# A change to a kernel

A Trainium2 kernel in raw Bass. Each change is traced through the code before it is run; then its result is given, and at the end why.

## The inputs

From the reference program:

~~~python
kernel_name = 'mk_macaron_d2_jaxref_r8_f25a0c'
~~~

The reference program's inputs, by name, type and shape:

~~~text
L0_attn_x: float32 [2, 1024, 128]
L0_attn_A_param: float32 [128]
L0_attn_B_vec: float32 [128]
L0_attn_C_vec: float32 [128]
L0_attn_D_vec: float32 [128]
L0_attn_W_proj: float32 [128, 128]
L0_attn_b_proj: float32 [128]
L0_attn_gamma: float32 [128]
L0_attn_beta: float32 [128]
L0_ffn_router_w: float32 [128, 16]
L0_ffn_router_b: float32 [16]
L0_ffn_gate_up_proj: float32 [16, 128, 256]
L0_ffn_gate_up_bias: float32 [16, 256]
L0_ffn_down_proj: float32 [16, 128, 128]
L0_ffn_down_bias: float32 [16, 128]
L1_attn_Wq: float32 [128, 128]
L1_attn_Wk: float32 [128, 128]
L1_attn_Wv: float32 [128, 128]
L1_attn_Wo: float32 [128, 128]
L1_attn_W_down_kv: float32 [128, 32]
L1_attn_W_up_k: float32 [32, 128]
L1_attn_W_up_v: float32 [32, 128]
L1_ffn_base_w: float32 [128, 128]
L1_ffn_base_b: float32 [128]
L1_ffn_gate_w: float32 [10, 128]
L1_ffn_lora_A: float32 [8, 16, 128]
L1_ffn_lora_B: float32 [8, 128, 16]
~~~

## The kernel

This version passes the check below. Parts that the changes do not touch are left out, as marked.

~~~python
import numpy as np
import concourse.bass as bass
from concourse import mybir
from contextlib import ExitStack
F32 = mybir.dt.float32
F32R = mybir.dt.float32r
ALU = mybir.AluOpType
ACT = mybir.ActivationFunctionType
AX = mybir.AxisListType
D = 128
NB, L = 2, 1024
T = NB * L
CH = 512
NC = T // CH
TPC = CH // 128
# ... lines 16 to 23 left out
H, HD = 16, 8
LAT = 32
G4, HG = 4, 4
KB = L // 128
QC = L // CH
SCALE = float(np.float32(1.0) / (np.sqrt(np.float32(D)) + np.float32(1e-8)))
CLAMP = 1.0e4
# ... lines 31 to 36 stand in the diff
UP_ON_ACT = (6, 24, 28, 38, 47, 59, 60, 70, 76, 86, 87, 92, 96, 104, 108)
BASE = {"in": (-14, -10, 2, 9), "ssm": (20, 34, 50, 66)}
# ... lines 39 to 60 left out
STAGES = {
# ... lines 62 to 69 left out
ONCE = {"ffn1a": {"first": 11, "second": 12}}
ORDERS = {
# ... lines 72 to 94 left out
def build(nc, io):
    ctx = ExitStack()
    with ctx:
        def sb(name, shape, dt=F32):
            return ctx.enter_context(nc.sbuf_tensor(name, shape, dt))
# ... lines 100 to 103 left out
        xn_parts = sb("xn_parts", [D, 2, T], F32R)
        xn_hi, xn_lo = xn_parts[:, 0, :], xn_parts[:, 1, :]
        ident = sb("ident", [128, 128])
        raw_w = sb("raw_w", [128, E0 * 3 * D])
# ... lines 108 to 151 left out
        glu = sb("glu", [128, 2, CH])
        up = sb("up", [128, 2, CH])
# ... lines 154 to 171 left out
        grow = sb("grow", [128, 2, L])
        k_decay = sb("k_decay", [128, 2, KB])
        fix = sb("fix", [128, 128])
        minus_one = sb("minus_one", [1, 128])
        half_one = sb("half_one", [1, 1])
        w0_parts = [w[:].rearrange("p e w d -> p (e w d)").rearrange("p (n i t) -> p n i t", n=3, i=2)
                    for w in (w0_hi, w0_lo)]
        q_stack = [w0_parts[g // 2][:, g % 2] for g in range(G4)]
        k_stack = [w0_parts[0][:, 2], sel0_all[:].rearrange("p e m -> p (e m)").rearrange("p (i t) -> p i t", i=2),
                   w0_parts[1][:, 2], score_all[:].rearrange("p (i t) -> p i t", i=2)]
# ... lines 182 to 194 stand in the diff
            at = CH * (c % QC)
            return score_all[:, at:at + CH], score_all[:, L + at:L + at + CH]
        gen_small = sb("gen_small", [128, 3])
# ... lines 198 to 204 stand in the diff
        flat = raw_w[:, E0 * 3 * D - NP * 2 * CH:]
        gen_s, gen_pt, gen_decays = flat[:, 0:L], flat[:, L:2 * L], flat[:, 2 * L:4 * L - 128]
# ... lines 207 to 213 stand in the diff
        T1, T2, LG, ST = (0, 1), 2, 5, 7
        Z, EW, OUT1 = 6, 3, 4
        G, U, S, O = 0, 1, (2, 3), 4
        SIDE_T1, SIDE_T2, SIDE = 5, 6, 7
        names = """x_loaded0 x_loaded1 x_loaded2 x_loaded3
# ... lines 219 to 228 left out
            z_ready z_copied ew_ready zs_ready zs_hi_ready zs_lo_ready out1_ready fin_ready out_copied
            cast_loaded prep_loaded stack0_loaded stack1_loaded stack2_loaded stack3_loaded
# ... lines 231 to 240 stand in the diff
        block = ctx.enter_context(nc.Block())
        def chunk(c):
            return slice(c * CH, (c + 1) * CH)
# ... lines 244 to 251 left out
        def side(engine, slot, chains, single={}):
# ... lines 253 to 260 left out
        def skewed(phase, engine, ops, once={}):
            stage, order, at = STAGES[phase], ORDERS[phase][engine], ONCE.get(phase, {})
            for step in range(NC + max(stage.values())):
                for name in once:
                    if at[name] == step:
                        once[name]()
                for name in order:
# ... lines 268 to 290 stand in the diff
        LATER = [(w_down[:], "w_down"), (w_up[:], "w_up"),
                 (grow[:], "grow"), (k_decay[:], "k_decay"), (fix[:], "fix")]
        @block.sync
        def _(sp):
            x_rows = io["x"].rearrange("(n p) d -> p n d", p=128)
            sp.dma_start(ident[:], io["ident"]).then_inc(s["ident_loaded"], 16)
# ... lines 297 to 301 left out
            for g in range(4):
                es = slice(per * g, per * (g + 1))
                sp.dma_start(raw[:, es, 0:2, :], io["gate_up"][:, es]).then_inc(s[f"w_loaded{g}"], 16)
                sp.dma_start(raw[:, es, 2, :], io["down"][:, es]).then_inc(s[f"w_loaded{g}"], 16)
            sp.dma_start(raw_s, io["squares"]).then_inc(s["squares_loaded"], 16)
            for dst, name in LATER:
                sp.dma_start(dst, io[name]).then_inc(s["prep_loaded"], 16)
            def stack(g, to, part, slots, at):
                rows = slice(H * HD // G4 * g, H * HD // G4 * (g + 1))
                for slot in slots:
# ... lines 312 to 335 stand in the diff
                sp.dma_start(out_rows[:, TPC * c:TPC * (c + 1), :], x_tok[:, TPC * c:TPC * (c + 1), :])\
                  .then_inc(s["out_stored"], 16)
            sp.wait_ge(s["out_stored"], 16 * NC)
        @block.gpsimd
        def _(pool):
# ... lines 341 to 368 left out
            def ssm_y_z(c):
                b = c % 2
                hi = L - 1 - c * CH % L
# ... lines 372 to 396 left out
            def split_squares(half):
                at = slice(4 * half, 4 * (half + 1))
# ... lines 399 to 401 left out
            def expert_lo(j):
# ... lines 403 to 405 left out
                pool.tensor_tensor(act_lo[:, j % NACT, :], act[:, j % NACT, :], act_hi[:, j % NACT, :].bitcast(F32),
                                   ALU.subtract).then_inc(s["lo_ready"], 1)
# ... lines 408 to 415 left out
            for slot in range(FIRST_SLOT, JOBS):
                side("pool", slot, chains, single)
# ... lines 418 to 427 stand in the diff
            for dst, name in SMALL:
                eng.dma_start(dst, io[name]).then_inc(s["small_loaded"], 16)
            def split_small():
# ... lines 431 to 434 left out
                eng.activation(db_hi[:], raw_db[:], ACT.Copy).then_inc(s["small_hi_ready"], 1)
# ... lines 436 to 523 left out
            def lora_hi(r, c):
# ... lines 525 to 528 left out
                eng.activation(act_hi[:, k % 2, :], act[:, k % 2, :], ACT.Copy).then_inc(s["zs_hi_ready"], 1)
            def keys_values(c):
                eng.wait_ge(s["kv_ready"], c + 1)
                if c >= 2:
                    eng.wait_ge(s["lat_ready"], c - 1)
                eng.activation(kv_f(c), bank[:, attn_banks(c)[1], :], ACT.Copy).then_inc(s["kv_copied"], 1)
# ... lines 535 to 541 stand in the diff
                eng.wait_ge(s["q_decayed"], 2 * c + 2)
                if c == 0:
                    eng.wait_ge(s["proj_ready"], NC)
                for i in range(2):
# ... lines 546 to 551 stand in the diff
                eng.activation(squares(c)[1], bank[:, attn_banks(c)[3], :], ACT.Square).then_inc(s["k_sq_ready"], 1)
            def key_hi(c):
                if c == 0:
                    eng.wait_ge(s["y_ready"], NC)
                for i in range(2):
                    eng.wait_ge(s["k_decayed"], 2 * c + i + 1)
# ... lines 558 to 564 stand in the diff
                keys_values(c)
                query_squares(c)
                query_hi(c)
            def attn_second(c):
                latents(c)
# ... lines 570 to 627 stand in the diff
                        eng.wait_ge(s["gen_neg"], n + 1)
                        eng.activation(gen_s, gen_s, ACT.Exp, bias=tops[:, b, 1:2],
                                       accum_out=tops[:, b, 2:3]).then_inc(s["gen_probs"], 1)
                        eng.wait_ge(s["gen_t"], n + 1)
                        eng.activation(gen_pt, bank[:, 2:4, :].rearrange("p a q -> p (a q)"), ACT.Copy)\
                           .then_inc(s["gen_tc"], 1)
# ... lines 634 to 663 left out
        def _(eng):
# ... lines 665 to 867 left out
            def query_decay(c):
                eng.wait_ge(s["q_ready"], c + 1)
                if c == 0:
                    eng.wait_ge(s["prep_loaded"], 16 * len(LATER))
                for i in range(2):
                    eng.scalar_tensor_tensor(out=q_f[:, i, :], in0=bank[:, attn_banks(c)[0], :], scalar=SCALE,
                                             in1=grow[:, 1 - i, place(c)], op0=ALU.mult, op1=ALU.mult)\
                        .then_inc(s["q_decayed"], 1)
            def query_lo(c):
                if c == 0:
                    eng.wait_ge(s["out1_ready"], NC)
                for i in range(2):
                    eng.wait_ge(s["q_hi_ready"], 2 * c + i + 1)
                    eng.tensor_tensor(q_lo[:, i, place(c)], q_f[:, i, :], q_hi[:, i, place(c)].bitcast(F32),
                                      ALU.subtract).then_inc(s["q_lo_ready"], 1)
            def key_decay(c):
                eng.wait_ge(s["k_sq_ready"], c + 1)
                for i in range(2):
                    eng.tensor_tensor(k_f[:, i, :], bank[:, attn_banks(c)[3], :], grow[:, i, place(c)], ALU.mult)\
                        .then_inc(s["k_decayed"], 1)
            def key_lo(c):
                eng.wait_ge(s["q_ready"], c + 1)
                for i in range(2):
                    eng.wait_ge(s["k_hi_ready"], 2 * c + i + 1)
                    eng.tensor_tensor(xn_parts[:, i, chunk(c)], k_f[:, i, :], k_hi[:, i, place(c)].bitcast(F32),
                                      ALU.subtract).then_inc(s["k_lo_ready"], 1)
            def maxima(c):
                b = c // QC
                eng.wait_ge(s["norms_ready"], c + 1)
                for i in range(2):
                    last = eng.reduce_max(head_max[:, b, i, c % QC:c % QC + 1], bank[:, attn_banks(c)[2 * i], :],
                                          axis=AX.X)
                last.then_inc(s["maxes_ready"], 1)
            def attn_first(c):
                query_decay(c)
                query_lo(c)
            def attn_second(c):
# ... lines 905 to 972 stand in the diff
                    with eng.Fori(0, KB) as qb:
                        eng.tensor_copy(gen_k, k_stack[g][:, 0, :].bitcast(F32))
# ... lines 975 to 981 stand in the diff
                            eng.wait_ge(s["gen_scored"], n + 1)
                            eng.scalar_tensor_tensor(out=gen_s, in0=bank[:, 0:2, :].rearrange("p a q -> p (a q)"),
                                                     scalar=gen_unscale, in1=grow[:, 1, :],
                                                     op0=ALU.mult, op1=ALU.mult).then_inc(s["gen_unscaled"], 1)
# ... lines 986 to 992 left out
                            eng.reduce_max(tops[:, b, 0:1], gen_s, axis=AX.X).then_inc(s["gen_max"], 1)
# ... lines 994 to 997 left out
                            eng.reciprocal(gen_recip, tops[:, b, 2:3]).then_inc(s["gen_recip"], 1)
                            eng.wait_ge(s["gen_recip"], n + 1)
                            eng.tensor_scalar(gen_heads[:, HD * j:HD * (j + 1)], bank[:, 4, 0:HD], gen_recip,
                                              None, ALU.mult).then_inc(s["gen_out"], 1)
                        eng.wait_ge(s["gen_out"], ((G4 * b + g) * KB + qb + 1) * HG)
# ... lines 1003 to 1008 stand in the diff
                    eng.tensor_tensor(xn_lo[:, chunk(c)], bank[:, heads_bank(c), :], xn_hi[:, chunk(c)].bitcast(F32),
                                      ALU.subtract).then_inc(s["ao_lo_ready"], 1)
            def attn_out(b):
                for c in range(QC * b, QC * (b + 1)):
                    eng.wait_ge(s["attn_out"], c + 1)
# ... lines 1014 to 1032 stand in the diff
            eng.memset(sel0_all[:].bitcast(F32), 0.0)
            eng.memset(score_all[:].bitcast(F32), 0.0).then_inc(s["pads_ready"], 1)
# ... lines 1035 to 1054 left out
        def _(pe):
# ... lines 1056 to 1176 left out
            def lora_front(r, c):
                k = (r - 2) * NC + c
                at = chunk(c)
# ... lines 1180 to 1188 left out
            def lora_back(r, c):
                k = (r - 2) * NC + c
                at = chunk(c)
# ... lines 1192 to 1204 left out
            def keys_values(c):
                at, out = chunk(c), bank[:, attn_banks(c)[1], :]
                pe.wait_ge(s["xn_ready"], nth_hi(LN_ATTN, c))
                if c == 0:
# ... lines 1209 to 1226 stand in the diff
                pe.wait_ge(s["lat_copied"], c + 1)
                pe.matmul(bank[:, attn_banks(c)[3], :], w_up[:, 0, :], lat_f(c), start=True, stop=True)\
                  .then_inc(s["k_ready"], 1)
            def values_in(c):
                for t in range(TPC):
                    last = pe.matmul(bank[:, attn_banks(c)[1], 128 * t:128 * (t + 1)],
                                     lat_f(c)[:, 128 * t:128 * (t + 1)], w_up[:, 1, :], start=True, stop=True)
                last.then_inc(s["v_ready"], 1)
# ... lines 1235 to 1240 stand in the diff
            def attn_first(c):
                keys_values(c)
                queries(c)
            def attn_second(c):
                latents(c)
# ... lines 1246 to 1281 stand in the diff
                                j = 2 * hp + a
                                rows = slice(32 * j, 32 * (j + 1))
                                last = pe.matmul(bank[:, 2 * (u % 3) + a, first:end],
# ... lines 1285 to 1325 stand in the diff
                    for j in range(HG):
                        n = (G4 * KB * b + block_of_queries) * HG + j
                        rows = slice(32 * j, 32 * (j + 1))
# ... lines 1329 to 1333 left out
                        for kb in range(KB):
                            last = pe.transpose(bank[:, 2 + kb // 4, 128 * (kb % 4):128 * (kb % 4 + 1)],
                                                gen_s[:, 128 * kb:128 * (kb + 1)], ident[:])
                        last.then_inc(s["gen_t"], 1)
                        pe.wait_ge(s["gen_tc"], n + 1)
                        for kb in range(KB):
# ... lines 1340 to 1350 stand in the diff
                                            ident[:])
                    last.then_inc(s["ao_t_ready"], 1)
            def attn_out(b):
                for c in range(QC * b, QC * (b + 1)):
                    pe.wait_ge(s["ao_lo_ready"], c + 1)
# ... lines 1356 to 1372 stand in the diff
                for b in range(NB):
                    attn_out(b)
# ... lines 1375 to 1395 left out
            def turn_back(c):
# ... lines 1397 to 1399 left out
                for t in range(TPC):
                    at = slice(c * CH + 128 * t, c * CH + 128 * (t + 1))
# ... lines 1402 to 1404 left out
def position_tables():
    t = np.arange(L, dtype=np.float64)
    side = np.array([-1.0, 1.0])
    grow = np.exp(-DECAY * side[:, None] * (t - L // 2))
# ... lines 1409 to 1451 left out
    arrays, io = {}, {}
# ... lines 1453 to 1455 left out
        io[name] = nc.dram_tensor(f"in_{name}", v.shape, mybir.dt.from_np(v.dtype), kind="ExternalInput").ap()
# ... lines 1457 to 1460 left out
~~~

## The check

Each version is built for the chip and then run in the instruction-level simulator with its race detector on. The run must end, and the outputs must be finite and agree with the reference within bounds. A version can fail by a data race, a semaphore race, a deadlock, NaN or inf, wrong values, a read of memory that it has not written, or a refusal by the build. The simulator fills memory that was never written with NaN and refuses most reads of bytes that still belong to an earlier tile.

## Change 1, to the kernel above

~~~diff
--- before.py
+++ after.py
@@ -31,6 +31,7 @@
 DECAY = 0.01 * 0.01
 VW = HD + 1
 NP = 4
+LATE_FIRST, LATE_STEP = 33, 8
 SAFE_BOUND = 40.0
 WQ, WK, WV, WO = 4, 5, 6, 7
 JOBS = 2 * NC * E0
@@ -182,13 +183,20 @@
         q_hi = gelu_parts[:].rearrange("p (i c) t -> p i (c t)", i=2)
         q_lo = act_parts[:, 0:4, :].rearrange("p (i c) t -> p i (c t)", i=2)
         k_hi = early[:].bitcast(F32R)
-        values = raw_w[:, 0:KB * H * VW].rearrange("p (k h v) -> p k h v", k=KB, h=H)
+        values = [v.rearrange("p (k h v) -> p k h v", k=KB, h=H)
+                  for v in (raw_w[:, 0:KB * H * VW], act[:].rearrange("p n t -> p (n t)")[:, 0:KB * H * VW])]
         probs = raw_w[:, E0 * 3 * D - NP * 2 * CH:].rearrange("p (n t) -> p n t", n=NP)
         q_f, k_f = glu_s, up
         def kv_f(c):
             return glu[:, c % 2, :]
         def lat_f(c):
             return tmp[0:LAT, c % 2, :]
+        def raw_of(parts, c):
+            return parts[:, c - QC, :]
+        def late_f(i):
+            return glu[:, i % 2, :]
+        def late(i):
+            return i % 2, QC + i // 2 % QC
         def place(c):
             return slice(c % QC * CH, (c % QC + 1) * CH)
         def squares(c):
@@ -198,7 +206,9 @@
         head_max = sb("head_max", [128, NB, 2, QC])
         tops = sb("tops", [128, NB, 3])
         bound = sb("bound", [1, NB, 2])
-        small_scores = sb("small_scores", [1, NB], mybir.dt.int32)
+        top_bound = sb("top_bound", [1, 1])
+        small_scores = sb("small_scores", [1, 1], mybir.dt.int32)
+        spare1 = sb("spare1", [1, 1])
         minus_c = sb("minus_c", [128, NB])
         out_t = resid
         out_recip = sb("out_recip", [128, TPC, HG])
@@ -207,7 +217,7 @@
         gen_k = act_hi[:, 0:2, :].rearrange("p a t -> p (a t)")
         gen_q = act_hi[:, 2, 0:128]
         gen_v = tmp[:].rearrange("p a t -> p (a t)")[:, 0:KB * HG * VW].rearrange("p (k h v) -> p k h v", k=KB, h=HG)
-        gen_decay = up[:].rearrange("p a t -> p (a t)")
+        gen_decay = glu[:].rearrange("p a t -> p (a t)")
         gen_heads = tmp[:, 1, CH - HG * HD:]
         gen_unscale, gen_recip, gen_spare = gen_small[:, 0:1], gen_small[:, 1:2], gen_small[:, 2:3]
         bank = ctx.enter_context(nc.psum_tensor("bank", [128, 8, CH], F32))
@@ -231,10 +241,8 @@
             kv_ready q_ready q_sq_ready q_decayed k_decayed kv_copied lat_ready lat_copied k_ready v_ready k_sq_ready
             k_hi_ready k_lo_ready v_copied q_hi_ready q_lo_ready norms_ready maxes_ready tops_ready
             tops_row bound_step bound_ready sqrt_ready minus_c_ready flag_ready neg_ready
-            ao_ready ao_t_ready ao_hi_ready ao_lo_ready attn_out""".split()
-        names += [f"{n}{b}" for b in range(NB) for n in
-                  ("scored", "fixed", "exped", "pv_done", "ot_copied", "ot_ready",
-                   "recip_ready", "normed")]
+            q_raw k_raw group_done max_ready ao_ready ao_t_ready ao_hi_ready ao_lo_ready attn_out""".split()
+        names += "scored fixed exped pv_done ot_copied ot_ready recip_ready normed".split()
         names += """gen_staged gen_scored gen_unscaled gen_clipped gen_decayed gen_max gen_neg gen_probs
             gen_t gen_tc gen_pv gen_recip gen_out gen_table""".split()
         s = {n: sem(n) for n in names}
@@ -268,23 +276,22 @@
                     if 0 <= step - stage[name] < NC:
                         ops[name](step - stage[name])
         def attn_banks(c):
-            return ((4, 5, 6, 7), (0, 1, 2, 3), (4, 5, 2, 3), (0, 1, 6, 7))[c]
+            return ((4, 5, 6, 7), (0, 1, 2, 3))[c % QC]
         def heads_bank(c):
             return c
         def out_bank(c):
             return 4 + c
-        def bound_bank(b):
-            return attn_banks(QC * b)[3]
+        BOUND = attn_banks(QC)[3]
         UNITS = G4 * QC * KB * 2
         def unit(u):
             i = u // 2 % KB
-            return u // (4 * KB), u // (2 * KB) % QC, i // 2 + i % 2 * (KB // 2), u % 2
+            return u // (4 * KB) % G4, u // (2 * KB) % QC, i // 2 + i % 2 * (KB // 2), u % 2
         def fixes(u):
             g, qc, kb, hp = unit(u)
             return 2 * (CH // 128) * (u // (2 * KB)) + 2 * (kb % (CH // 128)) + hp + 1
         SLOTS = 4
         def stacks_in(g, b):
-            return 16 * 2 * SLOTS * (QC if g == 0 else 1) * (b + 1)
+            return 16 * 2 * SLOTS * (b + (QC if g == 0 else 1))
         SMALL = [(raw_r[:, 0:E0], "router_w"), (raw_r[:, E0:E0 + E1], "gate_w"),
                  (router_b[:], "router_b"), (raw_db[0:E0, :], "down_bias"), (raw_db[E0:2 * E0, :], "down_bias"),
                  (b_gate[:], "b_gate"), (b_up[:], "b_up"), (vecs[:], "vecs")]
@@ -312,24 +319,29 @@
                     sp.dma_start(to[slot:128:SLOTS, :, at].bitcast(F32), part[rows].bitcast(F32))\
                       .then_inc(s[f"stack{g}_loaded"], 16)
             sp.wait_ge(s["down_done"], JOBS)
-            for b in range(NB):
-                if b >= 1:
-                    sp.wait_ge(s["ao_ready"], b)
-                for c in range(QC * b, QC * (b + 1)):
-                    sp.wait_ge(s["q_hi_ready"], 2 * c + 2)
-                    stack(0, q_stack[0], q_hi[:, :, place(c)], (0, 1), place(c))
-                    sp.wait_ge(s["q_lo_ready"], 2 * c + 2)
-                    stack(0, q_stack[0], q_lo[:, :, place(c)], (2, 3), place(c))
-                    sp.wait_ge(s["k_hi_ready"], 2 * c + 2)
-                    stack(0, k_stack[0], k_hi[:, :, place(c)], (0, 2), place(c))
-                    sp.wait_ge(s["k_lo_ready"], 2 * c + 2)
-                    stack(0, k_stack[0], xn_parts[:, :, chunk(c)], (1, 3), place(c))
-                sp.wait_ge(s["norms_ready"], QC * (b + 1))
-                for g in range(1, G4):
-                    stack(g, q_stack[g], q_hi, (0, 1), slice(0, L))
-                    stack(g, q_stack[g], q_lo, (2, 3), slice(0, L))
-                    stack(g, k_stack[g], k_hi, (0, 2), slice(0, L))
-                    stack(g, k_stack[g], xn_parts[:, :, L * b:L * (b + 1)], (1, 3), slice(0, L))
+            for c in range(QC):
+                sp.wait_ge(s["q_hi_ready"], 2 * c + 2)
+                stack(0, q_stack[0], q_hi[:, :, place(c)], (0, 1), place(c))
+                sp.wait_ge(s["q_lo_ready"], 2 * c + 2)
+                stack(0, q_stack[0], q_lo[:, :, place(c)], (2, 3), place(c))
+                sp.wait_ge(s["k_hi_ready"], 2 * c + 2)
+                stack(0, k_stack[0], k_hi[:, :, place(c)], (0, 2), place(c))
+                sp.wait_ge(s["k_lo_ready"], 2 * c + 2)
+                stack(0, k_stack[0], xn_parts[:, :, chunk(c)], (1, 3), place(c))
+            def whole_stack(g, b):
+                stack(g, q_stack[g], q_hi, (0, 1), slice(0, L))
+                stack(g, q_stack[g], q_lo, (2, 3), slice(0, L))
+                stack(g, k_stack[g], k_hi, (0, 2), slice(0, L))
+                stack(g, k_stack[g], xn_parts[:, :, L * b:L * (b + 1)], (1, 3), slice(0, L))
+            for g in range(1, G4):
+                if g == G4 - 1:
+                    sp.wait_ge(s["norms_ready"], NC)
+                whole_stack(g, 0)
+            for name in ("q_hi_ready", "q_lo_ready", "k_hi_ready", "k_lo_ready"):
+                sp.wait_ge(s[name], 2 * NC)
+            for g in range(G4):
+                sp.wait_ge(s["group_done"], g + 1)
+                whole_stack(g, 1)
             out_rows = io["out"].rearrange("(n p) d -> p n d", p=128)
             for c in range(NC):
                 sp.wait_ge(s["out_copied"], c + 1)
@@ -418,10 +430,19 @@
                 if slot >= 0:
                     expert_lo(slot)
             skewed("ffn1a", "pool", {"norm": lambda c: norm(LN_FFN1A, c), "b_norm": lambda c: norm(LN_ATTN, c)})
-            for b in range(NB):
-                pool.wait_ge(s["bound_ready"], b + 1)
-                pool.tensor_tensor(bound[:, b, 1:2], bound[:, b, 0:1], half_one[:], ALU.pow)\
-                    .then_inc(s["sqrt_ready"], 1)
+            pool.wait_ge(s["bound_ready"], 1)
+            pool.tensor_tensor(bound[:, :, 1], bound[:, :, 0], half_one[:, :].to_broadcast([1, NB]), ALU.pow)\
+                .then_inc(s["sqrt_ready"], 1)
+            def late_hi(i):
+                side, c = late(i)
+                part, whole, done = ((q_hi, "q_decayed", "q_hi_ready") if i < 2 * QC else
+                                     (k_hi, "k_decayed", "k_hi_ready"))
+                pool.wait_ge(s[whole], 2 * c + side + 1)
+                pool.tensor_scalar(part[:, side, place(c)], late_f(i), 1.0, None, ALU.mult).then_inc(s[done], 1)
+            for g in range(G4):
+                pool.wait_ge(s[f"stack{g}_loaded"], stacks_in(g, 0))
+            for i in range(4 * QC):
+                late_hi(i)
             skewed("ffn1b", "pool", {"norm": lambda c: norm(LN_FFN1B, c)})
         @block.scalar
         def _(eng):
@@ -535,7 +556,9 @@
             def query_squares(c):
                 if c >= 2:
                     eng.wait_ge(s["norms_ready"], c - 1)
-                eng.wait_ge(s["q_decayed"], 2 * c + 2)
+                    eng.wait_ge(s["q_raw"], c - 1)
+                else:
+                    eng.wait_ge(s["q_decayed"], 2 * c + 2)
                 eng.activation(squares(c)[0], bank[:, attn_banks(c)[0], :], ACT.Square, scale=SCALE)\
                    .then_inc(s["q_sq_ready"], 1)
             def query_hi(c):
@@ -546,6 +569,8 @@
                     eng.activation(q_hi[:, i, place(c)], q_f[:, i, :], ACT.Copy).then_inc(s["q_hi_ready"], 1)
             def latents(c):
                 eng.wait_ge(s["lat_ready"], c + 1)
+                if c >= 2:
+                    eng.wait_ge(s["v_ready"], c - 1)
                 eng.activation(lat_f(c), bank[0:LAT, attn_banks(c)[2], :], ACT.Copy).then_inc(s["lat_copied"], 1)
             def key_squares(c):
                 eng.wait_ge(s["k_ready"], c + 1)
@@ -558,7 +583,7 @@
                     eng.activation(k_hi[:, i, place(c)], k_f[:, i, :], ACT.Copy).then_inc(s["k_hi_ready"], 1)
             def values_out(c):
                 eng.wait_ge(s["v_ready"], c + 1)
-                eng.activation(values[:, TPC * (c % QC):TPC * (c % QC + 1), :, 0:HD],
+                eng.activation(values[c // QC][:, TPC * (c % QC):TPC * (c % QC + 1), :, 0:HD],
                                bank[:, attn_banks(c)[1], :].rearrange("p (t h d) -> p t h d", t=TPC, h=H), ACT.Copy)\
                    .then_inc(s["v_copied"], 1)
             def attn_first(c):
@@ -570,58 +595,56 @@
                 key_squares(c)
                 key_hi(c)
                 values_out(c)
-            def attn_pair(c, d):
-                keys_values(c)
-                query_squares(c)
-                latents(c)
-                query_hi(c)
-                keys_values(d)
-                key_squares(c)
-                key_hi(c)
-                query_squares(d)
-                latents(d)
-                query_hi(d)
-                values_out(c)
-                key_squares(d)
-                key_hi(d)
-                values_out(d)
-            def attn_fast(b):
-                for u in range(UNITS):
+            def attn_rest():
+                attn_first(1)
+                latents(1)
+                keys_values(2)
+                key_squares(1)
+                key_hi(1)
+                values_out(1)
+                query_squares(2)
+                latents(2)
+                keys_values(3)
+                key_squares(2)
+                values_out(2)
+                query_squares(3)
+                latents(3)
+                key_squares(3)
+                values_out(3)
+            def attn_fast():
+                for u in range(NB * UNITS):
                     g, qc, kb, hp = unit(u)
+                    b = u // UNITS
                     if kb // (CH // 128) == qc:
-                        eng.wait_ge(s[f"fixed{b}"], fixes(u))
+                        eng.wait_ge(s["fixed"], fixes(u))
                     else:
-                        eng.wait_ge(s[f"scored{b}"], u + 1)
+                        eng.wait_ge(s["scored"], u + 1)
                     if u >= NP:
-                        eng.wait_ge(s[f"pv_done{b}"], (u - NP) // 2 + 1)
+                        eng.wait_ge(s["pv_done"], (u - NP) // 2 + 1)
                     pair = bank[:, 2 * (u % 3):2 * (u % 3) + 2, :].rearrange("p a q -> p (a q)")
                     eng.activation(probs[:, u % NP, :], pair, ACT.Exp, bias=minus_c[:, b:b + 1])\
-                       .then_inc(s[f"exped{b}"], 1)
+                       .then_inc(s["exped"], 1)
             def attn_heads(b):
                 for c in range(QC * b, QC * (b + 1)):
                     eng.wait_ge(s["ao_t_ready"], c + 1)
                     eng.activation(xn_hi[:, chunk(c)], bank[:, heads_bank(c), :], ACT.Copy)\
                        .then_inc(s["ao_hi_ready"], 1)
             def attention():
-                attn_first(1)
-                attn_second(1)
-                for b in range(NB):
-                    if b >= 1:
-                        attn_pair(QC * b, QC * b + 1)
-                    eng.wait_ge(s["neg_ready"], b + 1)
-                    eng.activation(minus_c[:, b:b + 1], bank[:, bound_bank(b), 0:1], ACT.Copy)\
-                       .then_inc(s["minus_c_ready"], 1)
-                    eng.wait_ge(s["minus_c_ready"], b + 1)
-                    eng.wait_ge(s["flag_ready"], b + 1)
-                    fast = eng.value_load(small_scores[0:1, b:b + 1], min_val=0, max_val=1)
-                    with eng.If(fast):
-                        attn_fast(b)
-                    with eng.Else():
+                attn_rest()
+                eng.wait_ge(s["neg_ready"], 1)
+                eng.activation(minus_c[:], bank[:, BOUND, 0:NB], ACT.Copy).then_inc(s["minus_c_ready"], 1)
+                eng.wait_ge(s["minus_c_ready"], 1)
+                eng.wait_ge(s["flag_ready"], 1)
+                fast = eng.value_load(small_scores[0:1, 0:1], min_val=0, max_val=1)
+                with eng.If(fast):
+                    attn_fast()
+                with eng.Else():
+                    eng.dma_start(gen_decays, io["decay"]).then_inc(s["gen_table"], 16)
+                    for b in range(NB):
                         attn_general(b)
                 for b in range(NB):
                     attn_heads(b)
             def attn_general(b):
-                eng.dma_start(gen_decays, io["decay"]).then_inc(s["gen_table"], 16)
                 with eng.Fori(0, G4 * KB) as block_of_queries:
                     for j in range(HG):
                         n = (G4 * KB * b + block_of_queries) * HG + j
@@ -905,68 +928,104 @@
                 key_decay(c)
                 key_lo(c)
                 maxima(c)
-            def attn_pair(c, d):
-                query_decay(c)
-                query_lo(c)
-                key_decay(c)
-                key_lo(c)
-                query_decay(d)
-                query_lo(d)
-                maxima(c)
-                key_decay(d)
-                key_lo(d)
-                maxima(d)
-            def attn_bound(b):
-                eng.wait_ge(s["maxes_ready"], QC * (b + 1))
-                eng.tensor_reduce(tops[:, b, 0:2], head_max[:, b], axis=AX.X, op=ALU.max)\
-                    .then_inc(s["bound_step"], 1)
-                eng.wait_ge(s["bound_step"], b + 1)
-                eng.tensor_tensor(tops[:, b, 2:3], tops[:, b, 0:1], tops[:, b, 1:2], ALU.mult)\
+            def query_raw(c):
+                eng.wait_ge(s["q_ready"], c + 1)
+                eng.tensor_copy(raw_of(q_f, c), bank[:, attn_banks(c)[0], :]).then_inc(s["q_raw"], 1)
+            def key_raw(c):
+                eng.wait_ge(s["k_sq_ready"], c + 1)
+                eng.tensor_copy(raw_of(k_f, c), bank[:, attn_banks(c)[3], :]).then_inc(s["k_raw"], 1)
+            def attn_rest():
+                query_decay(1)
+                query_lo(1)
+                key_decay(1)
+                key_lo(1)
+                query_raw(2)
+                maxima(1)
+                key_raw(2)
+                query_raw(3)
+                maxima(2)
+                key_raw(3)
+                maxima(3)
+            def late_decay(i):
+                side, c = late(i)
+                if i == 0:
+                    eng.wait_ge(s["lat_ready"], NC)
+                if i < 2 * QC:
+                    eng.scalar_tensor_tensor(out=late_f(i), in0=raw_of(q_f, c), scalar=SCALE,
+                                             in1=grow[:, 1 - side, place(c)], op0=ALU.mult, op1=ALU.mult)\
+                        .then_inc(s["q_decayed"], 1)
+                else:
+                    eng.tensor_tensor(late_f(i), raw_of(k_f, c), grow[:, side, place(c)], ALU.mult)\
+                        .then_inc(s["k_decayed"], 1)
+            def late_lo(i):
+                side, c = late(i)
+                if i == 0:
+                    for g in range(G4):
+                        eng.wait_ge(s[f"stack{g}_loaded"], stacks_in(g, 0))
+                if i < 2 * QC:
+                    hi, lo, ready, done = q_hi, q_lo[:, side, place(c)], "q_hi_ready", "q_lo_ready"
+                else:
+                    hi, lo, ready, done = k_hi, xn_parts[:, side, chunk(c)], "k_hi_ready", "k_lo_ready"
+                eng.wait_ge(s[ready], 2 * c + side + 1)
+                eng.tensor_tensor(lo, late_f(i), hi[:, side, place(c)].bitcast(F32), ALU.subtract)\
+                    .then_inc(s[done], 1)
+            def attn_bound():
+                eng.wait_ge(s["maxes_ready"], NC)
+                eng.tensor_reduce(tops[:, :, 0:2], head_max[:], axis=AX.X, op=ALU.max).then_inc(s["bound_step"], 1)
+                eng.wait_ge(s["bound_step"], 1)
+                eng.tensor_tensor(tops[:, :, 2:3], tops[:, :, 0:1], tops[:, :, 1:2], ALU.mult)\
                     .then_inc(s["tops_ready"], 1)
-                eng.wait_ge(s["tops_row"], b + 1)
-                eng.reduce_max(bound[:, b, 0:1], bank[0:1, bound_bank(b), 0:128], axis=AX.X)\
-                    .then_inc(s["bound_ready"], 1)
-                eng.wait_ge(s["bound_ready"], b + 1)
-                eng.tensor_scalar(small_scores[:, b:b + 1], bound[:, b, 0:1], SAFE_BOUND ** 2, None, ALU.is_le)\
+                eng.wait_ge(s["tops_row"], 1)
+                eng.reduce_max(bound[:, :, 0], bank[0:1, BOUND, 0:NB * 128].rearrange("p (b t) -> p b t", b=NB),
+                               axis=AX.X).then_inc(s["bound_ready"], 1)
+                eng.reduce_max(top_bound[:], bank[0:1, BOUND, 0:NB * 128], axis=AX.X).then_inc(s["max_ready"], 1)
+                eng.wait_ge(s["max_ready"], 1)
+                eng.tensor_scalar(small_scores[:], top_bound[:], SAFE_BOUND ** 2, None, ALU.is_le)\
                     .then_inc(s["flag_ready"], 1)
-                eng.wait_ge(s["flag_ready"], b + 1)
-            def attn_fast(b):
+                eng.wait_ge(s["flag_ready"], 1)
+            def attn_fast():
                 def take_out(n):
-                    g, qc = n // QC, n % QC
                     o = 6 + n % 2
-                    eng.wait_ge(s[f"pv_done{b}"], KB * (n + 1))
+                    eng.wait_ge(s["pv_done"], KB * (n + 1))
                     if n >= 2:
-                        eng.wait_ge(s[f"ot_ready{b}"], n - 1)
-                    eng.tensor_copy(out_t[:, n % 2, :], bank[:, o, :]).then_inc(s[f"ot_copied{b}"], 1)
+                        eng.wait_ge(s["ot_ready"], n - 1)
+                    eng.tensor_copy(out_t[:, n % 2, :], bank[:, o, :]).then_inc(s["ot_copied"], 1)
                 def normalize(n):
-                    g, qc = n // QC, n % QC
+                    b, g, qc = n // (QC * G4), n // QC % G4, n % QC
                     rows = bank[:, 6 + n % 2, :].rearrange("p (t j m) -> p t j m", t=TPC, j=HG)
-                    eng.wait_ge(s[f"ot_ready{b}"], n + 1)
-                    eng.reciprocal(out_recip[:], rows[:, :, :, HD]).then_inc(s[f"recip_ready{b}"], 1)
-                    eng.wait_ge(s[f"recip_ready{b}"], n + 1)
+                    eng.wait_ge(s["ot_ready"], n + 1)
+                    eng.reciprocal(out_recip[:], rows[:, :, :, HD]).then_inc(s["recip_ready"], 1)
+                    eng.wait_ge(s["recip_ready"], n + 1)
                     at = KB * b + TPC * qc
                     place = x_tok[:, at:at + TPC, HG * HD * g:HG * HD * (g + 1)]
                     ins = eng.tensor_tensor(place.rearrange("p t (j d) -> p t j d", j=HG), rows[:, :, :, 0:HD],
                                             out_recip[:, :, :, None].to_broadcast([128, TPC, HG, HD]), ALU.mult)
-                    ins.then_inc(s[f"normed{b}"], 1)
-                for u in range(UNITS):
+                    ins.then_inc(s["normed"], 1)
+                for u in range(NB * UNITS):
                     g, qc, kb, hp = unit(u)
                     if kb // (CH // 128) == qc:
                         i = kb % (CH // 128)
                         turned = fix[:, None, :].to_broadcast([128, 2, 128])
                         pair = bank[:, 2 * (u % 3):2 * (u % 3) + 2, 128 * i:128 * (i + 1)]
-                        eng.wait_ge(s[f"scored{b}"], u + 1)
+                        eng.wait_ge(s["scored"], u + 1)
                         eng.tensor_tensor(pair, pair, turned, ALU.mult)\
-                            .then_inc(s[f"fixed{b}"], 1)
+                            .then_inc(s["fixed"], 1)
+                    if 0 < u <= UNITS and u % (UNITS // G4) == 0:
+                        eng.memset(spare1[:], 0.0).then_inc(s["group_done"], 1)
+                    i, at = (u - LATE_FIRST) // LATE_STEP, (u - LATE_FIRST) % LATE_STEP
+                    if at == 0 and 1 <= i <= 4 * QC:
+                        late_lo(i - 1)
+                    if at == 0 and 0 <= i < 4 * QC:
+                        late_decay(i)
                     n = u // (2 * KB)
                     if u % (2 * KB) == 5 and n > 0:
                         take_out(n - 1)
                     if u % (2 * KB) == 13 and n > 0:
                         normalize(n - 1)
-                take_out(G4 * QC - 1)
-                normalize(G4 * QC - 1)
+                take_out(NB * G4 * QC - 1)
+                normalize(NB * G4 * QC - 1)
             def attn_general(b):
-                eng.wait_ge(s["gen_table"], 16 * (b + 1))
+                eng.wait_ge(s["gen_table"], 16)
                 for g in range(G4):
                     eng.wait_ge(s[f"stack{g}_loaded"], stacks_in(g, b))
                 for g in range(G4):
@@ -975,7 +1034,7 @@
                         eng.tensor_copy(gen_q, q_stack[g][:, 0, bass.ds(128 * qb, 128)].bitcast(F32))
                         eng.tensor_copy(gen_unscale, k_decay[:, 0, bass.ds(qb, 1)])
                         eng.tensor_copy(gen_decay, gen_decays[:, bass.ds(L - 128 - 128 * qb, L)])
-                        eng.tensor_copy(gen_v, values[:, :, HG * g:HG * (g + 1), :])\
+                        eng.tensor_copy(gen_v, values[b][:, :, HG * g:HG * (g + 1), :])\
                             .then_inc(s["gen_staged"], 1)
                         for j in range(HG):
                             n = ((G4 * b + g) * KB + qb) * HG + j
@@ -1003,6 +1062,8 @@
                         eng.tensor_copy(gen_spare, gen_recip)
                         eng.tensor_copy(x_tok[:, bass.ds(KB * b + qb, 1), HG * HD * g:HG * HD * (g + 1)]
                                         .rearrange("p a d -> p (a d)"), gen_heads)
+                    if b == 0:
+                        eng.memset(spare1[:], 0.0).then_inc(s["group_done"], 1)
             def attn_heads(b):
                 for c in range(QC * b, QC * (b + 1)):
                     eng.wait_ge(s["ao_hi_ready"], c + 1)
@@ -1014,19 +1075,20 @@
                     eng.tensor_tensor(x[:, chunk(c)], bank[:, out_bank(c), :], x[:, chunk(c)], ALU.add)\
                         .then_inc(s["x_ready"], 1)
             def attention():
-                eng.memset(values[:, :, :, HD:VW], 1.0)
-                attn_first(1)
-                attn_second(1)
                 for b in range(NB):
-                    if b >= 1:
-                        attn_pair(QC * b, QC * b + 1)
-                    attn_bound(b)
-                    fast = eng.value_load(small_scores[0:1, b:b + 1], min_val=0, max_val=1)
-                    with eng.If(fast):
-                        attn_fast(b)
-                    with eng.Else():
-                        attn_general(b)
-                    eng.memset(tops[:, b, 0:1], 0.0).then_inc(s["ao_ready"], 1)
+                    eng.memset(values[b][:, :, :, HD:VW], 1.0)
+                attn_rest()
+                attn_bound()
+                fast = eng.value_load(small_scores[0:1, 0:1], min_val=0, max_val=1)
+                with eng.If(fast):
+                    attn_fast()
+                with eng.Else():
+                    attn_general(0)
+                    for i in range(4 * QC):
+                        late_decay(i)
+                        late_lo(i)
+                    attn_general(1)
+                eng.memset(tops[:, 0, 0:1], 0.0).then_inc(s["ao_ready"], 1)
                 for b in range(NB):
                     attn_heads(b)
                     attn_out(b)
@@ -1209,18 +1271,20 @@
                     pe.wait_ge(s["x_ready"], nth(X_FFN1A, NC - 1))
                 elif c == 1:
                     pe.wait_ge(s["xn_ready"], nth_hi(LN_ATTN, NC - 1))
+                else:
+                    pe.wait_ge(s["v_copied"], c - 1)
                 split_matmul(out, sq_hi[:, WK, :], sq_lo[:, WK, :], xn_hi[:, at], xn_lo[:, at], True, False)
                 split_matmul(out, sq_hi[:, WV, :], sq_lo[:, WV, :], xn_hi[:, at], xn_lo[:, at], False, True)\
                     .then_inc(s["kv_ready"], 1)
             def queries(c):
                 at = chunk(c)
+                if c >= 2:
+                    pe.wait_ge(s["maxes_ready"], c - 1)
                 split_matmul(bank[:, attn_banks(c)[0], :], sq_hi[:, WQ, :], sq_lo[:, WQ, :], xn_hi[:, at], xn_lo[:, at],
                              True, True).then_inc(s["q_ready"], 1)
             def latents(c):
                 pe.wait_ge(s["prep_loaded"], 16 * len(LATER))
                 pe.wait_ge(s["kv_copied"], c + 1)
-                if c == QC + 1:
-                    pe.wait_ge(s["ao_ready"], 1)
                 pe.matmul(bank[0:LAT, attn_banks(c)[2], :], w_down[:], kv_f(c), start=True, stop=True)\
                   .then_inc(s["lat_ready"], 1)
             def keys(c):
@@ -1235,6 +1299,10 @@
             def norms(c):
                 pe.wait_ge(s["q_sq_ready"], c + 1)
                 pe.wait_ge(s["k_sq_ready"], c + 1)
+                if c >= 2:
+                    pe.wait_ge(s["q_raw"], c - 1)
+                else:
+                    pe.wait_ge(s["q_decayed"], 2 * c + 2)
                 pe.matmul(bank[:, attn_banks(c)[0], :], same_head[:], squares(c)[0], start=True, stop=True)
                 pe.matmul(bank[:, attn_banks(c)[2], :], same_head[:], squares(c)[1], start=True, stop=True)\
                   .then_inc(s["norms_ready"], 1)
@@ -1246,36 +1314,46 @@
                 keys(c)
                 values_in(c)
                 norms(c)
-            def attn_pair(c, d):
-                latents(c)
-                keys_values(d)
-                keys(c)
-                values_in(c)
-                queries(d)
-                latents(d)
-                norms(c)
-                keys(d)
-                values_in(d)
-                norms(d)
-            def attn_bound(b):
-                pe.wait_ge(s["tops_ready"], b + 1)
-                pe.wait_ge(s["k_decayed"], 2 * QC * (b + 1))
-                pe.transpose(bank[0:1, bound_bank(b), 0:128], tops[:, b, 2:3], ident[:]).then_inc(s["tops_row"], 1)
-            def attn_spread(b):
-                pe.wait_ge(s["sqrt_ready"], b + 1)
-                pe.wait_ge(s["flag_ready"], b + 1)
-                pe.matmul(bank[:, bound_bank(b), 0:1], minus_one[:], bound[:, b, 1:2], start=True, stop=True)\
+            def attn_rest():
+                attn_first(1)
+                latents(1)
+                keys_values(2)
+                keys(1)
+                values_in(1)
+                queries(2)
+                latents(2)
+                norms(1)
+                keys_values(3)
+                keys(2)
+                values_in(2)
+                queries(3)
+                latents(3)
+                norms(2)
+                keys(3)
+                values_in(3)
+                norms(3)
+            def attn_bound():
+                pe.wait_ge(s["tops_ready"], 1)
+                pe.wait_ge(s["k_raw"], NC - QC)
+                for b in range(NB):
+                    last = pe.transpose(bank[0:1, BOUND, 128 * b:128 * (b + 1)], tops[:, b, 2:3], ident[:])
+                last.then_inc(s["tops_row"], 1)
+            def attn_spread():
+                pe.wait_ge(s["sqrt_ready"], 1)
+                pe.wait_ge(s["flag_ready"], 1)
+                pe.matmul(bank[:, BOUND, 0:NB], minus_one[:], bound[:, :, 1], start=True, stop=True)\
                   .then_inc(s["neg_ready"], 1)
-                pe.wait_ge(s["v_copied"], QC * (b + 1))
-                pe.wait_ge(s["minus_c_ready"], b + 1)
-            def attn_fast(b):
+                pe.wait_ge(s["v_copied"], NC)
+                pe.wait_ge(s["minus_c_ready"], 1)
+            def attn_fast():
                 def scores(u):
                     g, qc, kb, hp = unit(u)
+                    b = u // UNITS
                     if u % (UNITS // G4) == 0:
                         pe.wait_ge(s[f"stack{g}_loaded"], stacks_in(g, b))
                     before = min(max(128 * kb - CH * qc, 0), CH)
                     if u >= 3:
-                        pe.wait_ge(s[f"exped{b}"], u - 2)
+                        pe.wait_ge(s["exped"], u - 2)
                     for side, first, end in ((1, 0, before), (0, before, CH)):
                         for a in range(2):
                             if first < end:
@@ -1285,41 +1363,37 @@
                                                  k_stack[g][rows, side, 128 * kb:128 * (kb + 1)],
                                                  q_stack[g][rows, side, CH * qc + first:CH * qc + end],
                                                  start=True, stop=True, tile_position=(32 * j, 0))
-                    last.then_inc(s[f"scored{b}"], 1)
+                    last.then_inc(s["scored"], 1)
                 def weigh(t):
                     n, i = t // KB, t % KB
                     g, _, kb, _ = unit(2 * t)
+                    b = 2 * t // UNITS
                     if i == 0 and n >= 2:
-                        pe.wait_ge(s[f"normed{b}"], n - 1)
+                        pe.wait_ge(s["normed"], n - 1)
                     for j in range(HG):
                         u = 2 * t + j // 2
-                        pe.wait_ge(s[f"exped{b}"], u + 1)
-                        last = pe.matmul(bank[32 * j:32 * j + VW, 6 + n % 2, :], values[:, kb, HG * g + j, :],
+                        pe.wait_ge(s["exped"], u + 1)
+                        last = pe.matmul(bank[32 * j:32 * j + VW, 6 + n % 2, :], values[b][:, kb, HG * g + j, :],
                                          probs[:, u % NP, CH * (j % 2):CH * (j % 2 + 1)],
                                          start=i == 0, stop=i == KB - 1, tile_position=(0, 32 * j))
-                    last.then_inc(s[f"pv_done{b}"], 1)
+                    last.then_inc(s["pv_done"], 1)
                 def turn(n):
-                    pe.wait_ge(s[f"ot_copied{b}"], n + 1)
+                    pe.wait_ge(s["ot_copied"], n + 1)
                     for t in range(TPC):
                         last = pe.transpose(bank[:, 6 + n % 2, 128 * t:128 * (t + 1)],
                                             out_t[:, n % 2, 128 * t:128 * (t + 1)], ident[:])
-                    last.then_inc(s[f"ot_ready{b}"], 1)
-                steps = UNITS // 2
+                    last.then_inc(s["ot_ready"], 1)
+                steps = NB * UNITS // 2
                 for t in range(steps + 2):
                     if t < steps:
                         scores(2 * t)
-                    if t == steps and b + 1 < NB:
-                        pe.wait_ge(s[f"exped{b}"], UNITS - 2)
-                        keys_values(QC * (b + 1))
                     if t >= 2:
                         weigh(t - 2)
                     if t < steps:
                         scores(2 * t + 1)
                     if t % KB == 5 and t >= KB:
                         turn(t // KB - 1)
-                if b + 1 < NB:
-                    queries(QC * (b + 1))
-                turn(G4 * QC - 1)
+                turn(NB * G4 * QC - 1)
             def attn_general(b):
                 with pe.Fori(0, G4 * KB) as block_of_queries:
                     pe.wait_ge(s["gen_staged"], G4 * KB * b + block_of_queries + 1)
@@ -1340,11 +1414,8 @@
                             last = pe.matmul(bank[:, 4, 0:HD], gen_pt[:, 128 * kb:128 * (kb + 1)],
                                              gen_v[:, kb, j, 0:HD], start=kb == 0, stop=kb == KB - 1)
                         last.then_inc(s["gen_pv"], 1)
-                if b + 1 < NB:
-                    pe.wait_ge(s["ao_ready"], b + 1)
-                    attn_first(QC * (b + 1))
             def attn_heads(b):
-                pe.wait_ge(s["ao_ready"], b + 1)
+                pe.wait_ge(s["ao_ready"], 1)
                 for c in range(QC * b, QC * (b + 1)):
                     for t in range(TPC):
                         last = pe.transpose(bank[:, heads_bank(c), 128 * t:128 * (t + 1)], x_tok[:, TPC * c + t, :],
@@ -1356,17 +1427,14 @@
                     split_matmul(bank[:, out_bank(c), :], sq_hi[:, WO, :], sq_lo[:, WO, :], xn_hi[:, chunk(c)],
                                  xn_lo[:, chunk(c)], True, True).then_inc(s["attn_out"], 1)
             def attention():
-                attn_first(1)
-                attn_second(1)
-                for b in range(NB):
-                    if b >= 1:
-                        attn_pair(QC * b, QC * b + 1)
-                    attn_bound(b)
-                    attn_spread(b)
-                    fast = pe.value_load(small_scores[0:1, b:b + 1], min_val=0, max_val=1)
-                    with pe.If(fast):
-                        attn_fast(b)
-                    with pe.Else():
+                attn_rest()
+                attn_bound()
+                attn_spread()
+                fast = pe.value_load(small_scores[0:1, 0:1], min_val=0, max_val=1)
+                with pe.If(fast):
+                    attn_fast()
+                with pe.Else():
+                    for b in range(NB):
                         attn_general(b)
                 for b in range(NB):
                     attn_heads(b)
~~~

### Trace

1. Hunks in order.
 - Constants: `LATE_FIRST, LATE_STEP = 33, 8`.
 - Views: `values` becomes two buffers (`raw_w`, `act`). `raw_of`, `late_f` (in `glu`) and `late` are new.
 - Tiles: `top_bound` and `spare1` are new. `small_scores` is one word. `gen_decay` moves from `up` to `glu`.
 - Semaphores: `q_raw`, `k_raw`, `group_done`, `max_ready` are added, and eight per-batch pairs merge.
 - `attn_banks(c % QC)`, `BOUND`, `unit` with `% G4`, `stacks_in`.
 - SP: batch-1 stacks go out per group after `group_done`.
 - Pool: one `pow`, then `late_hi`.
 - Scalar, Vector and PE: `attn_rest` over chunks 1 to 3, one bound, one 256-unit fast loop, one branch.

2. PE banks in `attn_rest`. Chunks 0 and 2 use 4 to 7; chunks 1 and 3 use 0 to 3.
 - `keys_values(2)` writes bank 5 after `v_copied >= 1`, so `values_out(0)` has read it. `keys_values(3)` waits for 2 on bank 1.
 - `queries(2)` writes bank 4 after `maxes_ready >= 1`. `maxima(0)` comes after `key_decay(0)` on Vector, so banks 4, 6 and 7 are free for `queries`, `latents` and `keys` of chunk 2. `queries(3)` waits for 2 and frees 0, 2 and 3.
 - `norms(2)` overwrites banks 4 and 6. It waits `q_sq_ready` 3 and `q_raw` 1, the two readers of bank 4. `keys(2)` had waited `lat_copied` 3 for bank 6. `norms(3)` waits `q_raw` 2.

 Could two engines meet in one bank? Scalar squares bank 4 after `q_raw`, and Vector copies bank 7 after `k_sq_ready`. Each pair is serialized.

3. Does this interleaving deadlock? Scalar goes up to `values_out(1)`, then `query_squares(2)` needs `norms_ready` 1 and `q_raw` 1. Vector reaches `query_raw(2)` after `key_lo(1)`, which needs only `k_hi_ready` 4 and `q_ready` 2. `q_ready` 3 needs `maxes_ready` 1, already met.
 PE `queries(3)` needs `maxes_ready` 2; `maxima(1)` needs `norms_ready` 2, which PE issues before `keys_values(3)`. PE `latents(3)` needs `kv_copied` 4, which Scalar gives before `key_squares(2)`. `norms(2)` then needs `k_sq_ready` 3 from that `key_squares(2)`, whose `k_ready` 3 is already issued. Scalar's `query_squares(3)` needs `norms_ready` 2 and `q_raw` 2, and Vector's `query_raw(3)` needs only `q_ready` 4. Every wait looks backwards.

4. SBUF reuse there.
 - `kv_f(2)` is `glu[:, 0]`, written after `lat_ready` 1.
 - `lat_f(2)` waits `v_ready` 1, and `keys(0)` is earlier on PE.
 - `squares(2)` waits `norms_ready` 1.
 - `query_raw(2)` overwrites `glu_s[:, 0]`. Vector's `query_lo(1)` had waited `q_hi_ready` 4, so Scalar's reads are over. `key_raw(2)` on `up` follows `key_lo(1)` the same way.
 - `k_stack[3]` lies in `score_all`, where the squares live. SP takes `norms_ready` to NC before `g == 3`.

5. `act` as `values[1]`: 8·16·9 = 1152 floats, so three rows of 512. `gen_q = act_hi[:, 2, ...]` with matching `NACT` indexing suggests three rows exist; the declaration is left out. Does the `memset` of the ones column hit a live reader? Vector's `query_lo(0)` waited `out1_ready` to NC before writing `act_parts`, and that comes before `attention()` on its queue. The expert pieces of `act` were consumed by then, as SP's `down_done` also implies; the deciding `out1` lines are left out. PE waits `v_copied` NC, and `tops_ready`, which Vector posts after the memsets.

6. Bound. `tops[:, :, 0:2]` is [128, 2, 2] from [128, 2, 2, 2] reduced on X. PE waits `tops_ready` 1 and `k_raw` 2, so bank 7 has lost its chunk-2 reader. The two transposes fill columns 0 to 255 of partition 0. Vector reads [1, 2, 128] to [1, 2], then to [1, 1]. The PE spread into bank 7 waits `flag_ready`, which follows `max_ready`, so both reads are over. `pow` on Pool has only SBUF operands. Scalar's copy waits `neg_ready`, and PE waits `minus_c_ready` before bank 7 becomes an output bank.

7. Stack counts. One `whole_stack` is four calls of two slots, 8·16 = 128. Group 0, batch 0: two chunks give 256 = 128·(0 + 2); batch 1 gives 384. Other groups: 128, then 256. All match `stacks_in`.

8. Is a stack overwritten while PE still reads it? `group_done` comes at u = 32, 64, 96, 128. Each has `qc` 0 and `kb` 0, a diagonal unit, so Vector has just waited `scored >= u + 1`. The Trainium skill states on its TensorE page that matmuls complete in program order, so all scores of the finished group are done. The fourth arrives at u = 128, within `u <= UNITS`. PE needs `stack0` 384 there, which follows `group_done` 1, not 4. No cycle.

9. Late work. `late_decay(i)` runs at u = 33 + 8i, i = 0..7, last u = 89. `late_lo(i)` runs at u = 41 to 97. Index map: i = 0 is side 0, chunk 2; i = 3 is side 1, chunk 3; i = 4 returns to chunk 2 for keys; i = 7 is side 1, chunk 3.
 - Pool waits `q_decayed` 5 to 8, then `k_decayed` 5 to 8. Four of each came before.
 - `late_f` alternates halves. `late_decay(2)` at u = 49 overwrites half 0 after `late_lo(0)` at u = 41, which itself waited for Pool's `q_hi_ready` 5. The first write to `glu` waits `lat_ready` NC, its last PE reader.
 - `q_hi`, `k_hi` and `q_lo` are overwritten after all four `stack*_loaded` counts, on Pool and on Vector. `k_lo` goes to chunks 2 and 3 of `xn_parts`, whose PE readers precede `q_ready` 4.

10. Same-engine read after write: Vector's `late_decay` reads `query_raw` and `key_raw` outputs without naming `q_raw` or `k_raw`. The VectorE page warns that queue order alone does not make that safe. Here `maxima(3)` waited `norms_ready` 4, behind PE's `q_raw` 2, and `attn_bound` waited `tops_row`, behind `k_raw` 2. Completion is observed through PE.

11. Do two engines meet one wait on `q_hi_ready`? Scalar gives 4, then Pool 4. Pool starts only after stacks whose DMAs SP issued after `q_hi_ready` 4 and `k_hi_ready` 4. Ordered. Vector at u = 41 may stall on stack loads, but SP's batch-0 stacks need nothing from the fast loop; their last wait is `norms_ready` NC.

12. Fast loop over 256 units. `fixes(u)` grows by 8 per 16 units globally. `take_out(n - 1)` at u = 16n + 5 needs `pv_done` 8n, issued by PE at t = 8n + 1, whose `scores` precede. The last pair follows the loop: n = 15. `normalize` splits n into b, g, qc: n = 8 gives b 1, g 0, qc 0. `weigh` uses b = 2t // 128: t = 64 gives 1. Initial banks 0 to 5 are free by `maxes_ready` NC, `k_raw` 2 and `v_copied` NC.

13. General branch. One table DMA of 16 matches `gen_table` 16. `gen_decay` in `glu` spares the raw keys in `up`. `group_done` gets four increments in batch 0, then the late work, then batch 1 waits its stacks. `ao_ready` is posted once, and PE waits for 1; SP's old wait is gone.

14. Ranking: no fault was met. The riskiest access is the overwrite of batch-0 stacks during the running loop, closed by `wait_ge(s["scored"], u + 1)` ahead of the `group_done` memset. Next is `act` as the second value buffer, whose earlier users are partly unseen. The forecast is a pass.

Verdict before the run: it passes the check (chance of passing: 82 in 100).

### Result

The version passed the check. It also gave the right result on a Trainium2 chip.

## Why change 1 passed

A near version failed with a data race:

~~~text
PsumBankConflict: PSUM bank conflict (core 0): DVE READ(bank) and the earlier Activation READ(bank) both use PSUM bank 4, partitions 0-31, and nothing orders them: the earlier instruction is Activation instruction #476 and engine DVE is only synchronized with Activation instructions through #474.
Prior Instruction I-2075 : ACT Activation wait:S[q_ready]>=3 out=[dt.float32r@score_t_set:[[2048, 128], [1, 512]]] in=[dt.float32@bank_set+2048:[[4096, 128], [1, 512]], 0, 0.0883883461356163, 0] func=ActivationFunctionType.Square  update:S[q_sq_ready]++1
[cut]
~~~

From that version to this one:

~~~diff
--- before.py
+++ after.py
@@ -557,5 +557,5 @@
                 if c >= 2:
                     eng.wait_ge(s["norms_ready"], c - 1)
-                    eng.wait_ge(s["q_ready"], c + 1)
+                    eng.wait_ge(s["q_raw"], c - 1)
                 else:
                     eng.wait_ge(s["q_decayed"], 2 * c + 2)
@@ -933,5 +933,5 @@
                 eng.tensor_copy(raw_of(q_f, c), bank[:, attn_banks(c)[0], :]).then_inc(s["q_raw"], 1)
             def key_raw(c):
-                eng.wait_ge(s["k_ready"], c + 1)
+                eng.wait_ge(s["k_sq_ready"], c + 1)
                 eng.tensor_copy(raw_of(k_f, c), bank[:, attn_banks(c)[3], :]).then_inc(s["k_raw"], 1)
             def attn_rest():
~~~

Chunks 2 and 3 now leave raw queries and keys in PSUM with two readers on different engines: Scalar squares the bank and Vector copies it out. Both readers only need the producing matmul, so a wait on the producer orders neither against the other.

The near version had exactly that. Its Scalar square waited `q_ready`; the message shows the activation with `wait:S[q_ready]>=3`, which is c = 2, reading `bank_set+2048`, bank 4. It names a DVE read of bank 4, partitions 0-31, that nothing orders after it. That DVE read is likely `query_raw(2)`, which waits the same `q_ready` value. Two reads count as a conflict; the message says so, and the Trainium skill's PSUM page says reads against reads collide too.

This version chains the readers. For queries, `query_raw` posts `q_raw` and `query_squares` has `eng.wait_ge(s["q_raw"], c - 1)`: 1 for chunk 2, 2 for chunk 3. For keys the order is reversed: `key_squares` posts `k_sq_ready` and `key_raw` waits `c + 1` of it. The near version's `key_raw` waited `k_ready`, the same fault on banks 7 and 3; its run stopped at bank 4, so the key pair is not run.

PE's overwrites of banks 4 and 0 in `norms` also wait `q_raw`.

The trace in hindsight. Step 2 decided it: it asked whether two engines meet in one bank and answered with `q_raw` and `k_sq_ready`, the two waits the near version lacked. The later ranking put the stack overwrite and `act` first as riskiest, while the near run points to step 2's pair. Recounted and holding: 1152 floats in three rows of 512, `stacks_in` 256 and 384, late units 33 to 89 and 41 to 97, `group_done` at 32, 64, 96, 128.

Step 5 rested on the unseen `act` declaration and `out1` lines; the pass settles both for the simulator. Step 13's general branch is read from code only; no printed line shows which branch ran.

To carry over. When a change gives a PSUM bank a second reader on another engine, check that one reader waits, directly or through another engine, on the other's completion and not merely on the matmul that filled the bank.
